# A change to a kernel

A Trainium2 kernel in Tile for eight cores. Each change is traced through the code before it is run; then its result is given, and at the end why.

## The inputs

From the reference program:

~~~python
kernel_name = 'mk_seq_preln_d1_jaxref_r4_fa48b6'
_drawn_inputs = setup_float32
def setup_float32(seed: int=0):
    np.random.seed(seed)
    _w = jnp.asarray
    def _L0_attn_setup():
        import jax, jax.numpy as jnp
        import numpy as np
        H = 16
        W = 128
        NEG = -1000000000.0
        key = jax.random.key(0)
        k1, k2 = jax.random.split(key)
        x = jax.random.normal(k1, (4, 1024, 256), dtype=jnp.float32)
        w_qkv = jax.random.normal(k2, (256, 768), dtype=jnp.float32) * 0.02
        return {'x': x, 'w_qkv': w_qkv}
    _L0_attn_in = _L0_attn_setup()
    def _L0_ffn_setup():
        import jax, jax.numpy as jnp
        import numpy as np
        ALPHA = 1.702
        LIMIT = 7.0
        K = 2
        key = jax.random.key(0)
        ks = jax.random.split(key, 4)
        B, S, H, E, I = (1, 256, 256, 8, 256)
        return {'hidden_states': jax.random.normal(ks[0], (B, S, H), jnp.float32), 'router_weight': jax.random.normal(ks[1], (E, H), jnp.float32), 'router_bias': jnp.zeros((E,), jnp.float32), 'gate_up_proj': jax.random.normal(ks[2], (E, H, 2 * I), jnp.float32) * 0.02, 'gate_up_bias': jnp.zeros((E, 2 * I), jnp.float32), 'down_proj': jax.random.normal(ks[3], (E, I, H), jnp.float32) * 0.02, 'down_bias': jnp.zeros((E, H), jnp.float32)}
    _L0_ffn_in = _L0_ffn_setup()
    _d = {'L0_attn_x': _L0_attn_in['x'], 'L0_attn_w_qkv': _L0_attn_in['w_qkv'], 'L0_ffn_router_weight': _L0_ffn_in['router_weight'], 'L0_ffn_router_bias': _L0_ffn_in['router_bias'], 'L0_ffn_gate_up_proj': _L0_ffn_in['gate_up_proj'], 'L0_ffn_gate_up_bias': _L0_ffn_in['gate_up_bias'], 'L0_ffn_down_proj': _L0_ffn_in['down_proj'], 'L0_ffn_down_bias': _L0_ffn_in['down_bias']}
    _x0 = _d['L0_attn_x']
    _d['L0_attn_x'] = jax.random.normal(jax.random.fold_in(jax.random.key(0), 1), (32, 512, 256), dtype=_x0.dtype)
    del _x0
    return _d
def setup_float32(seed=0):
    import zlib
    import numpy as np
    out = dict(_drawn_inputs(seed))
    spreads = {'L0_ffn_router_bias': (0.0, 2.0),
     'L0_ffn_gate_up_bias': (0.0, 0.439),
     'L0_ffn_down_bias': (0.0, 0.1)}
    factors = {'L0_attn_w_qkv': 2.871}
    for name, (base, spread) in spreads.items():
        noise = np.random.default_rng([zlib.crc32(name.encode()), seed]).standard_normal(out[name].shape)
        drawn = base * np.exp(spread * noise) if base else spread * noise
        out[name] = jnp.asarray(drawn.astype(out[name].dtype))
    for name, factor in factors.items():
        out[name] = (out[name] * factor).astype(out[name].dtype)
    return out
def setup_inputs():
    return {k: jnp.asarray(v).astype(jnp.bfloat16) for k, v in setup_float32(0).items()}
~~~

## The kernel

This version passes the check below. Parts that the changes do not touch are left out, as marked.

~~~python
import math
import ml_dtypes
import numpy as np
from concourse import bass, mybir
from concourse.libnrt import PhysicalAddress
from concourse.replica_groups import get_dma_mask_from_physical, logical_to_physical_core_id
BF = mybir.dt.bfloat16
FP16 = mybir.dt.float16
F32 = mybir.dt.float32
I32 = mybir.dt.int32
U32 = mybir.dt.uint32
U16 = mybir.dt.uint16
ACT = mybir.ActivationFunctionType
OP = mybir.AluOpType
AX = mybir.AxisListType
POOL = mybir.EngineType.Pool
NSEQ = 4
L = 512
NT = L // 128
D = 256
H = 16
NE = 8
BLOCKS = [[0, 1], [2, 3]]
NB = len(BLOCKS)
TS = 128
GT = 6
MAXB = max(len(b) for b in BLOCKS)
EPS = 1e-5
ALPHA = 1.702
LIMIT = 7.0
GLU_LIMIT = ALPHA * LIMIT / (1 + math.exp(-ALPHA * LIMIT))
SAFE = (1e-30, 1e20)
def input_shard_spec():
    return {}
def _consts():
# ... lines 36 to 42 left out
    groups = {
        "b": (np.float32, {
# ... lines 45 to 48 left out
            "iota": np.tile(p, (128, 1)),
            "iota8": np.tile(np.arange(8), (128, 1)),
        }),
        "h": (np.float32, {"spread": spread.reshape(128, 1024)}),
        "f": (np.float32, {
            "par": np.stack([(p // 16) % 2 == 0, (p // 16) % 2 == 1], 1),
            "iota8f": np.tile(np.arange(8), (128, 1)),
            "tstart": np.tile(np.arange(2 * MAXB * NT + NE - 1) * TS, (128, 1)),
# ... lines 57 to 61 left out
    for g, (_, c) in groups.items():
# ... lines 63 to 68 left out
def _phys(logical):
    return PhysicalAddress.from_phys(logical_to_physical_core_id(logical))
def plain(tc, ins, out):
    nc = tc.nc
    V, PE, A = nc.vector, nc.tensor, nc.scalar
# ... lines 74 to 77 left out
    ):
        def const(v, name):
            src = nc.inline_tensor(np.ascontiguousarray(v).astype(ml_dtypes.bfloat16))
            t = fw.tile(list(v.shape), BF, name=name)
            nc.sync.dma_start(out=t[:], in_=src[:, :])
            return t
        ident, ones = const(np.eye(128), "f_ident"), const(np.ones((1, 128)), "f_ones")
        iota8 = const(np.tile(np.arange(8.0), (128, 1)), "f_iota8")
        wqkv = fw.tile([128, 2, 768], BF, name="f_wqkv")
        nc.sync.dma_start(out=wqkv[:], in_=ins["L0_attn_w_qkv"][:, :].rearrange("(k p) f -> p k f", p=128))
        gu = fw.tile([128, 2, NE, 512], BF, name="f_gu")
        dn = fw.tile([128, 2, NE, D], BF, name="f_dn")
# ... lines 90 to 93 left out
        gub, dnb = fw.tile([1, NE, 512], BF, name="f_gub"), fw.tile([1, NE, D], BF, name="f_dnb")
        nc.sync.dma_start(out=gub[:], in_=ins["L0_ffn_gate_up_bias"][:, :].rearrange("(o e) f -> o e f", o=1))
        nc.sync.dma_start(out=dnb[:], in_=ins["L0_ffn_down_bias"][:, :].rearrange("(o e) f -> o e f", o=1))
        rb, rw = fw.tile([1, NE], BF, name="f_rb"), fw.tile([128, D], BF, name="f_rw")
# ... lines 98 to 100 left out
        rwT = fw.tile([128, 2, NE], BF, name="f_rwT")
        pt = fp.tile([128, 2, 128], BF, name="f_pr", tag="t")
        for k in range(2):
            PE.transpose(pt[:, k], rw[:, k * 128 : (k + 1) * 128], ident[:])
        V.tensor_copy(out=rwT[:], in_=pt[:, :, 0:NE])
        def normed_T(src, name):
            st, mv = fs.tile([128, NT, 6], F32, name="f_st"), fs.tile([128, NT, 2], F32, name="f_mv")
            xh = fs.tile([128, NT, D], BF, name="f_xh")
            res = fs.tile([128, 2, L], BF, name=name)
            sd = fs.tile([128, NT, 1], F32, name="f_sd")
# ... lines 111 to 116 left out
            for t in range(NT):
# ... lines 118 to 120 left out
                pt = fp.tile([128, 2, 128], BF, name="f_pt", tag="t")
# ... lines 122 to 125 left out
        with tc.For_i(0, nseq, 1) as i:
            x = fs.tile([128, NT, D], BF, name="f_x")
            nc.sync.dma_start(out=x[:], in_=x_in[bass.ds(i, 1)].rearrange("o (t p) d -> p (o t) d", p=128))
            xT = normed_T(x, "f_xT")
            v = fs.tile([128, NT, D], BF, name="f_v")
            for t in range(NT):
                pv = fp.tile([128, D], F32, name="f_pv", tag="a")
# ... lines 133 to 135 left out
            x1 = fs.tile([128, NT, D], F32, name="f_x1")
            V.tensor_copy(out=x1[:], in_=x[:])
            for h in range(H):
                qk = fs.tile([16, 2, L], BF, name="f_qk")
                for o in range(2):
                    pq = fp.tile([16, L], F32, name="f_pq", tag="a")
# ... lines 142 to 145 left out
                for n in range(NT):
                    k0, k1 = max(n - 1, 0), min(n + 2, NT)
                    w = (k1 - k0) * 128
                    sc = fp.tile([128, 384], F32, name="f_sc", tag="s")
                    PE.matmul(sc[:, 0:w], qk[:, 0, n * 128 : (n + 1) * 128], qk[:, 1, k0 * 128 : k1 * 128], start=True, stop=True)
                    mx = fs.tile([128, 1], F32, name="f_mx")
                    V.reduce_max(out=mx[:], in_=sc[:, 0:w], axis=AX.X)
                    V.tensor_scalar(out=mx[:], in0=mx[:], scalar1=-0.25, scalar2=None, op0=OP.mult)
                    pe = fs.tile([128, 384], BF, name="f_pe")
                    A.activation(out=pe[:, 0:w], in_=sc[:, 0:w], func=ACT.Exp, bias=mx[:], scale=0.25)
                    sm = fs.tile([128, 1], F32, name="f_sm")
                    V.reduce_sum(out=sm[:], in_=pe[:, 0:w], axis=AX.X)
                    V.reciprocal(out=sm[:], in_=sm[:])
                    pt = fp.tile([128, 3, 128], BF, name="f_pp", tag="t")
                    pT = fs.tile([128, 3, 128], BF, name="f_pT")
# ... lines 161 to 163 left out
                    pa = fp.tile([128, 16], F32, name="f_pa", tag="a")
# ... lines 165 to 169 left out
            pw = fs.tile([128, NT, NE], F32, name="f_pw")
            for t in range(NT):
                tok = slice(t * 128, (t + 1) * 128)
                pl = fp.tile([128, NE], F32, name="f_pl", tag="a")
# ... lines 174 to 176 left out
                lg, top = fs.tile([128, NE], F32, name="f_lg"), fs.tile([128, 8], F32, name="f_top")
                idx, idf = fs.tile([128, 8], U32, name="f_idx"), fs.tile([128, 8], F32, name="f_idf")
# ... lines 179 to 182 left out
                nm, ev = fs.tile([128, 1], F32, name="f_nm"), fs.tile([128, 8], F32, name="f_ev")
# ... lines 184 to 188 left out
                w2 = fs.tile([128, NE], F32, name="f_w2")
# ... lines 190 to 194 left out
            for t in range(NT):
                tok = slice(t * 128, (t + 1) * 128)
                for e in range(NE):
                    pg = fp.tile([128, 512], F32, name="f_pg", tag="s")
# ... lines 199 to 201 left out
                    gate, sg, up = (fs.tile([128, D], F32, name=f"f_{q}") for q in ("gate", "sg", "up"))
                    ac = fs.tile([128, D], BF, name="f_ac")
# ... lines 204 to 206 left out
                    V.tensor_scalar(out=up[:], in0=pg[:, 256:512], scalar1=-LIMIT, scalar2=LIMIT, op0=OP.max, op1=OP.min)
                    V.scalar_tensor_tensor(out=ac[:], in0=up[:], scalar=1.0, in1=gate[:], op0=OP.add, op1=OP.mult)
                    pt = fp.tile([128, 2, 128], BF, name="f_pc", tag="t")
                    acT = fs.tile([128, 2, 128], BF, name="f_acT")
                    for k in range(2):
                        PE.transpose(pt[:, k], ac[:, k * 128 : (k + 1) * 128], ident[:])
                    V.tensor_copy(out=acT[:], in_=pt[:])
                    py = fp.tile([128, D], F32, name="f_py", tag="a")
                    for k in range(2):
                        PE.matmul(py[:], acT[:, k], dn[:, k, e], start=k == 0, stop=False)
                    PE.matmul(py[:], ones[:], dnb[:, e], start=False, stop=True)
                    V.scalar_tensor_tensor(out=x1[:, t], in0=py[:], scalar=pw[:, t, e : e + 1], in1=x1[:, t], op0=OP.mult, op1=OP.add)
            ob = fs.tile([128, NT, D], BF, name="f_ob")
            V.tensor_copy(out=ob[:], in_=x1[:])
            nc.sync.dma_start(out=out[bass.ds(i, 1)].rearrange("o (t p) d -> p (o t) d", p=128), in_=ob[:])
def kernel(tc, ins, outs):
    from contextlib import ExitStack
    nc = tc.nc
    x_in, w_in = ins["L0_attn_x"], ins["L0_attn_w_qkv"]
    rw_in, rb_in = ins["L0_ffn_router_weight"], ins["L0_ffn_router_bias"]
    gu_in, gub_in = ins["L0_ffn_gate_up_proj"], ins["L0_ffn_gate_up_bias"]
    dn_in, dnb_in = ins["L0_ffn_down_proj"], ins["L0_ffn_down_bias"]
    out = outs[0]
    es = ExitStack()
    with es:
        P = lambda name, bufs=1: es.enter_context(tc.sbuf_pool(name=name, bufs=bufs))
# ... lines 233 to 244 left out
        ps_sc = es_sc.enter_context(tc.psum_pool(name="ps_sc", bufs=2))
        pid = nc.sync.partition_id()
        xs = [pers.tile([128, NT, D], BF, name=f"x{s}") for s in range(NSEQ)]
        def load_x(s):
            nc.sync.dma_start(
                out=xs[s][:],
                in_=x_in[bass.ds(pid * NSEQ + s, 1)].rearrange("o (t p) d -> p (o t) d", p=128),
            )
        load_x(0)
        cst = {}
        tables = _consts()
        def load_consts(g, dt, np_dt):
            off, table = tables[g]
            src = nc.inline_tensor(table.astype(np_dt))
            t = cpool.tile([128, table.shape[1]], dt, name=f"c_{g}")
            nc.scalar.dma_start(out=t[:], in_=src[:, :])
            for k, (o, n) in off.items():
                cst[k] = t[:, o : o + n]
        load_consts("b", BF, ml_dtypes.bfloat16)
        load_consts("f", F32, np.float32)
        wqkv = cpool.tile([128, 2, 768], BF, name="wqkv")
# ... lines 266 to 268 left out
        kz = [pers.tile([128, 2, 4, L], BF, name=f"kz{i}") for i in range(2)]
        for f in range(2):
            nc.vector.memset(kz[0][:, f], 0.0)
            nc.gpsimd.memset(kz[1][:, f], 0.0)
        mhalf = cpool.tile([128, NT, 1], F32, name="mhalf")
        nc.gpsimd.memset(mhalf[:], -0.5)
        for s in range(1, NSEQ):
            load_x(s)
        vaug = [pers.tile([128, H, 17], BF, name=f"vaug{i}") for i in range(NSEQ * NT)]
        wall = cpool.tile([128, NE, 1536], BF, name="wall")
        wgu = wall[:, :, 0:1024].rearrange("p e (k f) -> p e k f", k=2)
        wdn = wall[:, :, 1024:1536].rearrange("p e (k f) -> p e k f", k=2)
        dnb = cpool.tile([128, NE, D], BF, name="dnb")
        rwT = cpool.tile([128, 2, NE], BF, name="rwT")
        def load_router():
            rw = cpool.tile([128, D], BF, name="rw")
            nc.gpsimd.memset(rw[:], 0.0)
            nc.sync.dma_start(out=rw[0:NE], in_=rw_in[:, :])
            rlast = cpool.tile([128, 1], F32, name="rlast")
            nc.vector.tensor_copy(out=rlast[:], in_=rw[:, 255:256])
            nc.vector.tensor_scalar(out=rw[:], in0=rw[:], scalar1=rlast[:], scalar2=None, op0=OP.subtract)
            nc.sync.dma_start(out=rw[0:NE, 255:256], in_=rb_in[:].rearrange("(e o) -> e o", o=1))
            pt = ps_m.tile([128, 2, 128], BF, name="pt_rw", tag="m")
            for k in range(2):
                nc.tensor.transpose(pt[:, k], rw[:, k * 128 : (k + 1) * 128], ident)
            nc.vector.tensor_copy(out=rwT[:], in_=pt[:, :, 0:NE])
        def load_experts():
            load_consts("h", FP16, np.float16)
            for k in range(2):
                rows = slice(k * 128, (k + 1) * 128)
                nc.sync.dma_start(out=wgu[:, :, k], in_=gu_in[:, rows, :].rearrange("e p f -> p e f"))
                nc.sync.dma_start(out=wdn[:, :, k], in_=dn_in[:, rows, :].rearrange("e p f -> p e f"))
            gub = cpool.tile([NE, 512], BF, name="gub")
            nc.sync.dma_start(out=gub[:], in_=gub_in[:, :])
            nc.gpsimd.tensor_scalar(out=gub[:, 256:512], in0=gub[:, 256:512], scalar1=1.0, scalar2=None, op0=OP.add)
            for h in range(2):
                wlast = ygp.tile([128, 4, 512], BF, name="wlast", tag="yg")
                nc.sync.dma_start(
                    out=wlast[:],
                    in_=gu_in[4 * h : 4 * h + 4, 255:256, :].rearrange("e o f -> o e f").to_broadcast([128, 4, 512]),
                )
                for e in range(4):
                    nc.gpsimd.tensor_tensor(
                        out=wgu[:, 4 * h + e], in0=wgu[:, 4 * h + e],
                        in1=wlast[:, e : e + 1].to_broadcast([128, 2, 512]), op=OP.subtract,
                    )
            nc.gpsimd.dma_start(out=wgu[127:128, :, 1, :], in_=gub[:])
            nc.gpsimd.memset(dnb[:], 0.0)
            nc.sync.dma_start(
                out=dnb[0:2], in_=dnb_in[:, :].rearrange("(o e) f -> o e f", o=1).to_broadcast([2, NE, D])
            )
        x1 = xs
        x2T = [pers.tile([128, len(q) * L, 2], BF, name=f"x2T{b}") for b, q in enumerate(BLOCKS)]
        recs = pers.tile([128, NSEQ * NT, H], F32, name="recs")
        top = [
            [blk.tile([128, len(q) * NT, 8], dt, name=f"top{b}{n}") for n, dt in (("v", F32), ("i", U32))]
            for b, q in enumerate(BLOCKS)
        ]
        obuf = xs
        stage = [nc.dram_tensor(f"stage{s}", [128, 7, NT, D], BF)[:, :, :, :] for s in range(3)]
        stage += [pers.tile([128, 7, NT, D], BF, name=f"stage{s}") for s in range(3, NSEQ)]
        flag = pers.tile([128, 1], F32, name="flag")
        flags = pers.tile([128, 7, 1], F32, name="flags")
        NROW = NSEQ * NT * H
        nc.gpsimd.memset(flags[:], float(NROW))
        V = nc.vector
        def rsqrt_newton(out, v):
            shp = list(v.shape)
            y = small.tile(shp, F32, name="ny")
            a = small.tile(shp, F32, name="na")
            V.tensor_scalar(out=a[:].bitcast(I32), in0=v[:].bitcast(I32), scalar1=1, scalar2=None, op0=OP.arith_shift_right)
            V.tensor_scalar(
                out=y[:].bitcast(I32), in0=a[:].bitcast(I32), scalar1=-1.0, scalar2=float(0x5F3759DF), op0=OP.mult, op1=OP.add
            )
            for i in range(2):
                V.tensor_tensor(out=a[:], in0=y[:], in1=y[:], op=OP.mult)
                V.tensor_tensor(out=a[:], in0=a[:], in1=v[:], op=OP.mult)
                V.tensor_scalar(out=a[:], in0=a[:], scalar1=-0.5, scalar2=1.5, op0=OP.mult, op1=OP.add)
                V.tensor_tensor(out=out[:] if i else y[:], in0=y[:], in1=a[:], op=OP.mult)
        def layernorm(src, dst, urgent):
            st = small.tile([128, NT, 6], F32, name="st")
            mv = small.tile([128, NT, 2], F32, name="mv")
            for t in range(NT):
                nc.vector.bn_stats(out=st[:, t], in_=src[:, t])
            for t in range(NT):
                nc.vector.bn_aggr(out=mv[:, t], in_=st[:, t])
            rs = small.tile([128, NT, 1], F32, name="rs")
            ve = small.tile([128, NT, 1], F32, name="ve")
            nc.vector.tensor_scalar(out=ve[:], in0=mv[:, :, 1:2], scalar1=EPS, scalar2=None, op0=OP.add)
            if urgent:
                rsqrt_newton(rs, ve)
            else:
                nc.gpsimd.tensor_tensor(out=rs[:], in0=ve[:], in1=mhalf[:], op=OP.pow)
            for t in range(NT):
                (nc.vector if urgent else nc.gpsimd).tensor_scalar(
                    out=dst[:, t], in0=src[:, t], scalar1=mv[:, t, 0:1], scalar2=rs[:, t],
                    op0=OP.subtract, op1=OP.mult,
                )
        pre = {}
        def pre_attn(s):
            xh = seqp.tile([128, NT, D], BF, name="xh")
            layernorm(xs[s], xh, s == 0)
            yield 2
            pt = ps_m.tile([128, 2, L], BF, name="pt", tag="m")
            for k in range(2):
                for t in range(NT):
                    nc.tensor.transpose(pt[:, k, t * 128 : (t + 1) * 128], xh[:, t, k * 128 : (k + 1) * 128], ident)
                if k == 0:
                    yield 1
            xT = seqp.tile([128, 2, L], BF, name="xT")
            nc.vector.tensor_copy(out=xT[:], in_=pt[:])
            yield 2
            kT = seqp.tile([128, 2, L], BF, name="kT")
            qe = seqp.tile([128, 2, 2, L], BF, name="qe")
            for f in range(2):
                pk = ps_m.tile([128, L], F32, name="pk", tag="m")
                for k in range(2):
                    nc.tensor.matmul(pk[:], wqkv[:, k, 256 + f * 128 : 256 + (f + 1) * 128], xT[:, k], start=k == 0, stop=k == 1)
                nc.vector.tensor_copy(out=kT[:, f], in_=pk[:])
                for j in range(4):
                    rows = slice(32 * j, 32 * j + 32)
                    if s == 0:
                        nc.vector.tensor_copy(out=kz[0][rows, f, j], in_=kT[rows, f])
                    else:
                        nc.sync.dma_start(out=kz[s % 2][rows, f, j], in_=kT[rows, f])
                yield 1
                pq = ps_m.tile([128, L], F32, name="pq", tag="m")
                for k in range(2):
                    nc.tensor.matmul(pq[:], wqkv[:, k, f * 128 : (f + 1) * 128], xT[:, k], start=k == 0, stop=k == 1)
                if s > 1:
                    qs = seqp.tile([128, L], BF, name="qs", bufs=1)
                    nc.vector.tensor_copy(out=qs[:], in_=pq[:])
                for r in range(2):
                    if s == 0:
                        nc.scalar.activation(out=qe[:, f, r], in_=pq[:], func=ACT.Copy, scale=par[:, r : r + 1])
                    else:
                        (nc.gpsimd if s > 1 else nc.vector).tensor_scalar(
                            out=qe[:, f, r], in0=qs[:] if s > 1 else pq[:], scalar1=par[:, r : r + 1], scalar2=None, op0=OP.mult
                        )
                yield 1
            for t in range(NT):
                nc.gpsimd.memset(vaug[s * NT + t][:, :, 16:17], 1.0)
                pv = ps_m.tile([128, D], F32, name="pv", tag="m")
                for k in range(2):
                    nc.tensor.matmul(pv[:], xT[:, k, t * 128 : (t + 1) * 128], wqkv[:, k, 512:768], start=k == 0, stop=k == 1)
                nc.vector.tensor_copy(
                    out=vaug[s * NT + t][:, :, 0:16], in_=pv[:].rearrange("p (h e) -> p h e", h=H)
                )
                yield 1
            pre[s] = (kz[s % 2], qe)
        def q_range(kb):
            return max(kb - 1, 0), min(kb + 2, NT)
        ex, pa, todo = {}, {}, []
        def av(s, n, f, r):
            if (f, r) == (0, 0):
                pa[n] = ps_av.tile([128, H, 17], F32, name="pa")
# ... lines 425 to 433 left out
            if (f, r) == (1, 1):
                g = s * NT + n
                nc.vector.reciprocal(out=recs[:, g, :], in_=pa[n][:, :, 16])
                at = small.tile([128, H, 16], BF, name="at")
                nc.vector.tensor_tensor(
                    out=at[:], in0=pa[n][:, :, 0:16], in1=recs[:, g, :].unsqueeze(2).to_broadcast([128, H, 16]), op=OP.mult
                )
                nc.vector.tensor_tensor(
                    out=x1[s][:, n], in0=xs[s][:, n], in1=at[:].rearrange("p h e -> p (h e)"), op=OP.add
                )
        def av_next():
            if todo:
                av(*todo.pop(0))
        def attn(s):
            kz, qe = pre.pop(s)
            for kb in range(NT):
                a, b = q_range(kb)
                n = (b - a) * 128
                g = 4 if n == 256 else 2
                for f in range(2):
                    for r in range(2):
                        et = expp.tile([128, 4, 384], BF, name="et")
                        ex[s, kb, f, r] = et
                        for j0 in range(0, 4, g):
                            sc = ps_sc.tile([128, g, 1024 // g], F32, name="sc")
# ... lines 459 to 463 left out
                            nc.scalar.activation(
                                out=et[:, j0 : j0 + g, 0:n], in_=sc[:, :, 0:n], func=ACT.Exp, scale=0.25
                            )
                            if j0 == 0:
                                av_next()
                        todo.extend((s, m, f, r) for m in ([kb - 1] if kb else []))
                        yield
            todo.extend((s, NT - 1, f, r) for f in range(2) for r in range(2))
        def post(s):
            b, sb = next((b, q.index(s)) for b, q in enumerate(BLOCKS) if s in q)
            xh = seqp.tile([128, NT, D], BF, name="xh")
            layernorm(x1[s], xh, s == NSEQ - 1)
            nc.gpsimd.memset(xh[:, :, 255:256], 1.0)
            yield 5 if s == NSEQ - 1 else 8
            pt = ps_m.tile([128, 2, L], BF, name="pt", tag="m")
            for k in range(2):
                for t in range(NT):
                    nc.tensor.transpose(pt[:, k, t * 128 : (t + 1) * 128], xh[:, t, k * 128 : (k + 1) * 128], ident)
                if k == 0:
                    yield 1
            nc.vector.tensor_copy(
                out=x2T[b][:, sb * L : (sb + 1) * L, :], in_=pt[:].rearrange("p k t -> p t k")
            )
            yield 2
            pl = ps_m.tile([128, NT, NE], F32, name="pl", tag="m")
            for t in range(NT):
                for k in range(2):
                    o = sb * L + t * 128
                    nc.tensor.matmul(pl[:, t, :], x2T[b][:, o : o + 128, k], rwT[:, k, :], start=k == 0, stop=k == 1)
            lg = small.tile([128, NT, NE], F32, name="lg")
            nc.vector.tensor_copy(out=lg[:], in_=pl[:])
            for t in range(NT):
                g = sb * NT + t
                V.max(out=top[b][0][:, g], in_=lg[:, t])
                V.max_index(out=top[b][1][:, g], in_max=top[b][0][:, g], in_values=lg[:, t])
            if s == BLOCKS[b][-1]:
                yield from route(b)
        def sizes(b):
            ntb = len(BLOCKS[b]) * NT
            ntiles = 2 * ntb * 128 // TS + NE - 1
            return ntb, ntiles, -(-ntiles // GT) * GT
        def route(b):
            NTB, NTILES, NTILES_G = sizes(b)
            TB = NTB * 128
            vals, idx = top[b]
            ev = blk.tile([128, NTB, 8], F32, name=f"ev{b}")
            V.tensor_tensor(out=ev[:], in0=vals[:], in1=vals[:, :, 0:1].to_broadcast([128, NTB, 8]), op=OP.subtract)
            nc.scalar.activation(out=ev[:], in_=ev[:], func=ACT.Tanh, scale=0.5)
            den = blk.tile([128, NTB, 8], F32, name=f"den{b}")
            V.tensor_scalar(out=den[:], in0=ev[:], scalar1=-1.0, scalar2=1.0, op0=OP.mult, op1=OP.add)
            V.reciprocal(out=den[:], in_=den[:])
            V.scalar_tensor_tensor(out=ev[:], in0=ev[:], scalar=1.0, in1=den[:], op0=OP.add, op1=OP.mult)
            sm = blk.tile([128, NTB], F32, name=f"sm{b}")
            V.reduce_sum(out=sm[:], in_=ev[:], axis=AX.X)
            V.reciprocal(out=sm[:], in_=sm[:])
            pw = blk.tile([128, 2, NTB], F32, name=f"pw{b}")
# ... lines 520 to 523 left out
            m12 = blk.tile([128, 2, NTB, NE], F32, name=f"m12{b}")
# ... lines 525 to 529 left out
            mm = blk.tile([128, NTB, NE], BF, name=f"mm{b}")
            V.tensor_tensor(out=mm[:], in0=m12[:, 0], in1=m12[:, 1], op=OP.add)
            yield 3
            pr = ps_m.tile([128, NTB + 1, NE], F32, name="pr", tag="m")
            nc.tensor.matmul(pr[:, 0:NTB, :], upper, mm[:], start=True, stop=False, skip_group_check=True)
            for i in range(NTB):
                nc.tensor.matmul(
                    pr[:, i + 1 :, :], ones, mm[:, i : i + 1, :].to_broadcast([128, NTB - i, NE]),
                    start=False, stop=i == NTB - 1, skip_group_check=True,
                )
            ci = blk.tile([128, NE], I32, name=f"ci{b}")
            V.tensor_scalar(out=ci[:], in0=pr[:, NTB, :], scalar1=float(TS - 1), scalar2=None, op0=OP.add)
            sh = int(math.log2(TS))
            V.tensor_scalar(out=ci[:], in0=ci[:], scalar1=sh, scalar2=sh, op0=OP.arith_shift_right, op1=OP.logical_shift_left)
            cf = blk.tile([128, NE], F32, name=f"cf{b}")
            V.tensor_copy(out=cf[:], in_=ci[:])
            end = blk.tile([128, NE], F32, name=f"end{b}")
            zero8 = blk.tile([128, NE], F32, name=f"zero8{b}")
            nc.gpsimd.memset(zero8[:], 0.0)
            V.tensor_tensor_scan(out=end[:], data0=cf[:], data1=zero8[:], initial=0.0, op0=OP.add, op1=OP.add)
            beg = blk.tile([128, NE], F32, name=f"beg{b}")
            V.tensor_tensor(out=beg[:], in0=end[:], in1=cf[:], op=OP.subtract)
            rk = blk.tile([128, NTB, NE], F32, name=f"rk{b}")
            V.tensor_tensor(out=rk[:], in0=pr[:, 0:NTB, :], in1=beg[:].unsqueeze(1).to_broadcast([128, NTB, NE]), op=OP.add)
            sl = blk.tile([128, 2, NTB, NE], F32, name=f"sl{b}")
            for k in range(2):
                V.tensor_tensor(out=sl[:, k], in0=m12[:, k], in1=rk[:], op=OP.mult)
            slot = blk.tile([128, 2 * NTB], F32, name=f"slot{b}")
            V.reduce_sum(out=slot[:], in_=sl[:].rearrange("p k t e -> p (k t) e"), axis=AX.X)
            cmp = blk.tile([1, NTILES, NE], F32, name=f"cmp{b}")
# ... lines 560 to 563 left out
            te = blk.tile([1, NTILES], F32, name=f"te{b}")
            V.reduce_sum(out=te[:], in_=cmp[:], axis=AX.X)
            tei = blk.tile([1, NTILES], I32, name=f"tei{b}")
            V.tensor_scalar(out=tei[:], in0=te[:], scalar1=float(NE - 1), scalar2=None, op0=OP.min)
            sloti = blk.tile([128, 2 * NTB], I32, name=f"sloti{b}")
            V.tensor_copy(out=sloti[:], in_=slot[:])
            rt = blk.tile([128, 2, 2 * NTB], I32, name=f"rt{b}")
            V.tensor_scalar(out=rt[:, 0], in0=sloti[:], scalar1=TS - 1, scalar2=None, op0=OP.bitwise_and)
            V.tensor_scalar(out=rt[:, 1], in0=sloti[:], scalar1=sh, scalar2=None, op0=OP.arith_shift_right)
            rtf = blk.tile([128, 2, 2 * NTB], BF, name=f"rtf{b}")
            V.tensor_copy(out=rtf[:], in_=rt[:])
            ohr = blk.tile([128, 2 * NTB, TS], FP16, name="ohr")
# ... lines 576 to 579 left out
            oht = blk.tile([128, 2 * NTB, NTILES_G], FP16, name="oht")
# ... lines 581 to 584 left out
            rhs = blk.tile([128, 2 * NTB, 2, NTILES_G], FP16, name="rhs")
# ... lines 586 to 593 left out
            )
            yield 6 if late else 7
            pi = ps_m.tile([128, 2, NTILES_G], F32, name="pi", tag="m")
            for q in range(2 * NTB):
                nc.tensor.matmul(pi[:], ohr[:, q], rhs[:, q], start=q == 0, stop=q == 2 * NTB - 1)
            tv = blk.tile([128, 2, NTILES_G], F32, name=f"tv{b}")
            V.tensor_copy(out=tv[:], in_=pi[:])
            v, pslot = tv[:, 0], tv[:, 1]
            ta = blk.tile([128, NTILES_G], F32, name=f"ta{b}")
            V.scalar_tensor_tensor(out=ta[:], in0=v, scalar=-1.0, in1=v, op0=OP.mult, op1=OP.max)
            tok = blk.tile([128, NTILES_G], F32, name=f"tok{b}")
            V.tensor_scalar(out=tok[:], in0=ta[:], scalar1=-1.0, scalar2=0.0, op0=OP.add, op1=OP.max)
            tokh = blk.tile([128, NTILES_G], FP16, name=f"tokh{b}")
            V.tensor_scalar(out=tokh[:], in0=tok[:], scalar1=float(TB - 1), scalar2=None, op0=OP.min)
            yield 2
            pgi = ps_m.tile([128, 8, NTILES_G], F32, name="pgi", tag="m")
            for c in range(8):
                nc.tensor.matmul(pgi[:, c], cst["spread"][:, c * 128 : (c + 1) * 128], tokh[:], start=True, stop=True)
            gi = blk.tile([128, NTILES_G * TS // 16], U16, name=f"gi{b}")
            V.tensor_copy(out=gi[:].rearrange("p (t c) -> p c t", c=8), in_=pgi[:])
            second = blk.tile([128, NTILES_G], F32, name=f"second{b}")
            V.tensor_scalar(out=second[:], in0=v, scalar1=0.0, scalar2=float(TB), op0=OP.is_lt, op1=OP.mult)
            none = blk.tile([128, NTILES_G], F32, name=f"none{b}")
            V.tensor_scalar(out=none[:], in0=v, scalar1=0.0, scalar2=float(4 * TB), op0=OP.is_equal, op1=OP.mult)
            V.scalar_tensor_tensor(out=ta[:], in0=ta[:], scalar=-1.0, in1=second[:], op0=OP.add, op1=OP.add)
            dest = blk.tile([128, NTILES_G], I32, name=f"dest{b}")
            V.tensor_tensor(out=dest[:], in0=ta[:], in1=none[:], op=OP.add)
            routed[b] = tei, dest, pslot, gi
            gather(b, 0)
        routed, scatters, ydram, late = {}, {}, {}, []
        xg = {}
        def gather(b, g):
            gi = routed[b][3]
            xg[b, g] = xgp.tile([128, GT * TS], U32, name="xg")
            nc.gpsimd.indirect_copy(
                out=xg[b, g][:], data=x2T[b][:].rearrange("p t k -> p (t k)").bitcast(U32),
                idxs=gi[:, g * GT * TS // 16 : (g + 1) * GT * TS // 16], i_know_this_is_slow=True,
            )
        def experts(b):
            NTB, NTILES, NTILES_G = sizes(b)
            TB = NTB * 128
            tei, dest, pslot, _ = routed[b]
            ydram[b] = nc.dram_tensor(f"y_rows{b}", [2 * TB, D], BF)
# ... lines 637 to 639 left out
            def gate_up(j):
                g, gj = divmod(j, GT)
                if (gj == 0 and (b, g) not in xg) or (gj == 1 and (g + 1) * GT < NTILES):
                    gather(b, g if gj == 0 else g + 1)
                xv = xg[b, g][:].bitcast(BF).rearrange("p (t k) -> p t k", k=2)
                e = nc.values_load(
                    tei[0:1, j : j + 1], engines={mybir.EngineType.PE}, min_val=0, max_val=NE - 1,
                    skip_runtime_bounds_check_because="a count of experts, clamped to NE - 1",
                )
                pg = psum["pg"].tile([128, 512], F32, name="pg")
# ... lines 650 to 655 left out
                th = moe.tile([128, D], BF, name="th", bufs=5)
                nc.scalar.activation(out=th[:], in_=gate, func=ACT.Silu, scale=ALPHA)
                uc = moe.tile([128, D], BF, name="uc", bufs=5)
                V.tensor_scalar(out=uc[:], in0=up, scalar1=1.0 - LIMIT, scalar2=1.0 + LIMIT, op0=OP.max, op1=OP.min)
                ac = moe.tile([128, 2, 128], BF, name="ac", bufs=5)
                last["ac"] = V.scalar_tensor_tensor(
                    out=ac[:].rearrange("p c t -> p (c t)"), in0=th[:], scalar=GLU_LIMIT, in1=uc[:], op0=OP.min, op1=OP.mult
                ).ins
                return e, ac
            def transpose(e, ac):
                pt = ps_m.tile([128, 2, 128], BF, name="pt_ac", tag="m")
                for k in range(2):
                    nc.tensor.transpose(pt[:, k], ac[:, k], ident)
                act = moe.tile([128, 2, 128], BF, name="act")
                nc.scalar.activation(out=act[:], in_=pt[:], func=ACT.Copy)
                return e, act
            def down(j, e, act):
                py = ps_m.tile([128, D], F32, name="py", tag="m")
                nc.tensor.matmul(py[:], rowb, bflat[:, bass.ds(e * 256, 256)], start=True, stop=False)
                for k in range(2):
                    nc.tensor.matmul(
                        py[:], act[:, k], wflat[:, bass.ds(e * 1536 + (1024 + k * 256), 256)], start=False, stop=k == 1
                    )
                y = late[0].tile([128, D], BF, name="y")
                nc.scalar.activation(out=y[:], in_=py[:], func=ACT.Copy, scale=pslot[:, j : j + 1])
                sc = nc.gpsimd.indirect_dma_start(
                    out=yd[:, :], out_offset=bass.IndirectOffsetOnAxis(ap=dest[:].bitcast(U32)[:, j : j + 1], axis=0),
                    in_=y[:], in_offset=None, bounds_check=2 * TB - 1, oob_is_err=False,
                )
                for one in scat:
                    tc.declare_no_dep(sc.ins, one, reason="rows are distinct")
                scat.append(sc.ins)
            gu, tr = {}, {}
            for j in range(NTILES + 3):
# ... lines 690 to 693 left out
                if 0 <= j - 3:
                    down(j - 3, *tr.pop(j - 3))
                yield
        last = {}
        def behind(inst, other):
            tc.add_manual_dep(
                inst, other.name,
                mybir.DependencyInfo(mybir.DependencyClass.NoSync, mybir.DependencyReason.DATA), reason="order",
            )
        def combine(b):
            src = ydram[b][:, :].rearrange("(k t p) d -> p k t d", k=2, p=128)
            for sb, s in enumerate(BLOCKS[b]):
                yg = ygp.tile([128, 2, NT, D], BF, name="yg", tag="yg")
                for k in range(2):
                    ld = nc.sync.dma_start(out=yg[:, k], in_=src[:, k, sb * NT : (sb + 1) * NT])
                    for one in scatters[b]:
                        tc.add_manual_dep(
                            ld.ins, one.name,
                            mybir.DependencyInfo(mybir.DependencyClass.Sync, mybir.DependencyReason.DATA), reason="rows",
                        )
                for k in range(2):
                    last["add"] = V.tensor_tensor(out=xs[s][:], in0=xs[s][:], in1=yg[:, k], op=OP.add).ins
                    behind(last["add"], last["ac"])
        with tc.collective(replica_groups=[list(range(8))], shared_outs=[t[:] for t in stage] + [flags[:]], sems=NSEQ + 1) as cc:
            def check_rows():
                cl = blk.tile([128, NSEQ * NT, H], F32, name="cl")
                V.tensor_scalar(out=cl[:], in0=recs[:], scalar1=SAFE[0], scalar2=SAFE[1], op0=OP.max, op1=OP.min)
                V.tensor_tensor(out=cl[:], in0=cl[:], in1=recs[:], op=OP.is_equal)
                V.reduce_sum(out=flag[:], in_=cl[:].rearrange("p g h -> p (g h)"), axis=AX.X)
            def unsafe_rows():
                low = small.tile([128, 1], F32, name="low")
                red = V.tensor_reduce(out=low[:], in_=flags[:, :, 0], axis=AX.X, op=OP.min)
                behind(red.ins, last["add"])
                V.tensor_tensor(out=low[:], in0=low[:], in1=flag[:], op=OP.min)
                bad = small.tile([128, 1], BF, name="bad")
                V.tensor_scalar(out=bad[:], in0=low[:], scalar1=NROW - 0.5, scalar2=None, op0=OP.is_lt)
                pb = ps_m.tile([1, 1], F32, name="pb", tag="m")
                nc.tensor.matmul(pb[:], bad[:], ones[:, 0:1], start=True, stop=True)
                badi = blk.tile([1, 1], I32, name="badi")
                V.tensor_copy(out=badi[:], in_=pb[:])
                return nc.values_load(badi[0:1, 0:1], min_val=0, max_val=128)
            def send(b):
                for arm in tc.SwitchCoreId([POOL], n=128):
                    r = arm.logical % 8
                    base = arm.logical - r
                    if r:
                        to = _phys(base)
                        for s in BLOCKS[b]:
                            cc.remote_dma(
                                stage[s][:, r - 1], obuf[s][:], remote_sem=cc.sems[s], pid=to.pnc, routing_id=to.rid,
                                dma_engine_mask=get_dma_mask_from_physical(arm.pa.phys, to.phys),
                            )
                        if b == 0:
                            cc.remote_dma(
                                flags[:, r - 1], flag[:], remote_sem=cc.sems[NSEQ], pid=to.pnc, routing_id=to.rid,
                                dma_engine_mask=get_dma_mask_from_physical(arm.pa.phys, to.phys),
                            )
                    elif b == 0:
                        cc.wait_entry_barrier(synchronizes=[t[:] for t in stage] + [flags[:]])
            def collect(b):
                for arm in tc.SwitchCoreId([POOL], n=128):
                    r = arm.logical % 8
                    base = arm.logical - r
                    if r == 0:
                        n = sum(
                            get_dma_mask_from_physical(_phys(base + q).phys, arm.pa.phys).bit_count() for q in range(1, 8)
                        )
                        for s in BLOCKS[b]:
                            cc.wait_inc(cc.sems[s], n, acquire=[stage[s][:]])
                        if b == 0:
                            cc.wait_inc(cc.sems[NSEQ], n, acquire=[flags[:]])
                for s in BLOCKS[b]:
                    for q in range(8):
                        nc.sync.dma_start(
                            out=out[NSEQ * q + s].rearrange("(t p) d -> p t d", p=128),
                            in_=stage[s][:, q - 1] if q else obuf[s][:], cond=(pid == 0), cond_hint=True,
                        )
            def run(gen):
                for _ in gen:
                    pass
            step, waiting = [0], []
            def later(gen, start, urgent=False):
                waiting.append([step[0] + start, gen, urgent])
            def tick():
                for one in [w for w in waiting if w[0] <= step[0]]:
                    with tc.high_priority() if one[2] else ExitStack():
                        delay = next(one[1], None)
                    if delay is None:
                        waiting.remove(one)
                    else:
                        one[0] = step[0] + delay
                step[0] += 1
            in_order = lambda: tc.manual_schedule(engines={mybir.EngineType.PE})
            psum = {}
            with in_order():
                with tc.high_priority():
                    run(pre_attn(0))
                load_router()
                for s in range(NSEQ):
                    if s + 1 < NSEQ:
                        later(pre_attn(s + 1), 0)
                    if s:
# ... lines 796 to 809 left out
                es_exp.close()
                late.append(es.enter_context(tc.sbuf_pool(name="late", bufs=16)))
                later(post(NSEQ - 1), 0, True)
                tick()
                for _ in e0:
                    tick()
                while waiting:
                    tick()
                e1 = experts(1)
                for _ in range(10):
                    next(e1)
                check_rows()
                combine(0)
            send(0)
            with in_order():
                run(e1)
            collect(0)
            combine(1)
            send(1)
            unsafe = unsafe_rows()
            collect(1)
    with tc.If(unsafe > 0):
        plain(tc, ins, out)
~~~

## The check

Each version is built for the chip and then run in the instruction-level simulator with its race detector on. The run must end, and the outputs must be finite and agree with the reference within bounds. A version can fail by a data race, a semaphore race, a deadlock, NaN or inf, wrong values, a read of memory that it has not written, or a refusal by the build. The simulator fills memory that was never written with NaN and refuses most reads of bytes that still belong to an earlier tile. Tile gives a tile its slot at its first write; tiles of one tag take their slots in the order in which the code first writes them, while other ready work may be reordered; a deadlock over slots is found when the kernel is built. The race detector takes semaphore waits and drains, with what follows from them, as order. Queue order serves between TensorE's matmuls and transposes, except in the row-tile case below; on another engine it does not order a compute instruction's write after an earlier compute instruction's read, whatever the distance. It also counts as data races, when nothing orders them, two engines on one PSUM bank and 32-partition quadrant, reads included; two matmuls from different row tiles of one tiling mode into one bank and quadrant; and two Pool instructions in which different Q7 cores both read or both write the same 16 partitions, the cores being counted from each operand's start partition. A wait on an engine's compute instruction covers its earlier compute instructions. Most reads of SBUF or PSUM bytes last written under another tensor's name are refused, padding included.

## Change 1, to the kernel above

~~~diff
--- before.py
+++ after.py
@@ -345,7 +345,7 @@
                 V.tensor_tensor(out=a[:], in0=a[:], in1=v[:], op=OP.mult)
                 V.tensor_scalar(out=a[:], in0=a[:], scalar1=-0.5, scalar2=1.5, op0=OP.mult, op1=OP.add)
                 V.tensor_tensor(out=out[:] if i else y[:], in0=y[:], in1=a[:], op=OP.mult)
-        def layernorm(src, dst, urgent):
+        def layernorm(src, dst, urgent, by):
             st = small.tile([128, NT, 6], F32, name="st")
             mv = small.tile([128, NT, 2], F32, name="mv")
             for t in range(NT):
@@ -360,14 +360,14 @@
             else:
                 nc.gpsimd.tensor_tensor(out=rs[:], in0=ve[:], in1=mhalf[:], op=OP.pow)
             for t in range(NT):
-                (nc.vector if urgent else nc.gpsimd).tensor_scalar(
+                by.tensor_scalar(
                     out=dst[:, t], in0=src[:, t], scalar1=mv[:, t, 0:1], scalar2=rs[:, t],
                     op0=OP.subtract, op1=OP.mult,
                 )
         pre = {}
         def pre_attn(s):
             xh = seqp.tile([128, NT, D], BF, name="xh")
-            layernorm(xs[s], xh, s == 0)
+            layernorm(xs[s], xh, s == 0, nc.gpsimd if s in (1, 3) else V)
             yield 2
             pt = ps_m.tile([128, 2, L], BF, name="pt", tag="m")
             for k in range(2):
@@ -472,18 +472,20 @@
         def post(s):
             b, sb = next((b, q.index(s)) for b, q in enumerate(BLOCKS) if s in q)
             xh = seqp.tile([128, NT, D], BF, name="xh")
-            layernorm(x1[s], xh, s == NSEQ - 1)
+            layernorm(x1[s], xh, False, V)
             nc.gpsimd.memset(xh[:, :, 255:256], 1.0)
-            yield 5 if s == NSEQ - 1 else 8
+            yield 5
             pt = ps_m.tile([128, 2, L], BF, name="pt", tag="m")
             for k in range(2):
                 for t in range(NT):
                     nc.tensor.transpose(pt[:, k, t * 128 : (t + 1) * 128], xh[:, t, k * 128 : (k + 1) * 128], ident)
                 if k == 0:
                     yield 1
-            nc.vector.tensor_copy(
-                out=x2T[b][:, sb * L : (sb + 1) * L, :], in_=pt[:].rearrange("p k t -> p t k")
-            )
+            to, src = x2T[b][:, sb * L : (sb + 1) * L, :], pt[:].rearrange("p k t -> p t k")
+            if s == NSEQ - 1:
+                nc.scalar.activation(out=to, in_=src, func=ACT.Copy)
+            else:
+                V.tensor_copy(out=to, in_=src)
             yield 2
             pl = ps_m.tile([128, NT, NE], F32, name="pl", tag="m")
             for t in range(NT):
@@ -705,7 +707,7 @@
             for sb, s in enumerate(BLOCKS[b]):
                 yg = ygp.tile([128, 2, NT, D], BF, name="yg", tag="yg")
                 for k in range(2):
-                    ld = nc.sync.dma_start(out=yg[:, k], in_=src[:, k, sb * NT : (sb + 1) * NT])
+                    ld = (nc.scalar if b == NB - 1 else nc.sync).dma_start(out=yg[:, k], in_=src[:, k, sb * NT : (sb + 1) * NT])
                     for one in scatters[b]:
                         tc.add_manual_dep(
                             ld.ins, one.name,
@@ -717,13 +719,14 @@
         with tc.collective(replica_groups=[list(range(8))], shared_outs=[t[:] for t in stage] + [flags[:]], sems=NSEQ + 1) as cc:
             def check_rows():
                 cl = blk.tile([128, NSEQ * NT, H], F32, name="cl")
-                V.tensor_scalar(out=cl[:], in0=recs[:], scalar1=SAFE[0], scalar2=SAFE[1], op0=OP.max, op1=OP.min)
+                first = V.tensor_scalar(out=cl[:], in0=recs[:], scalar1=SAFE[0], scalar2=SAFE[1], op0=OP.max, op1=OP.min)
+                behind(first.ins, last["ac"])
                 V.tensor_tensor(out=cl[:], in0=cl[:], in1=recs[:], op=OP.is_equal)
                 V.reduce_sum(out=flag[:], in_=cl[:].rearrange("p g h -> p (g h)"), axis=AX.X)
             def unsafe_rows():
                 low = small.tile([128, 1], F32, name="low")
                 red = V.tensor_reduce(out=low[:], in_=flags[:, :, 0], axis=AX.X, op=OP.min)
-                behind(red.ins, last["add"])
+                behind(red.ins, last["ac"])
                 V.tensor_tensor(out=low[:], in0=low[:], in1=flag[:], op=OP.min)
                 bad = small.tile([128, 1], BF, name="bad")
                 V.tensor_scalar(out=bad[:], in0=low[:], scalar1=NROW - 0.5, scalar2=None, op0=OP.is_lt)
@@ -763,7 +766,7 @@
                         if b == 0:
                             cc.wait_inc(cc.sems[NSEQ], n, acquire=[flags[:]])
                 for s in BLOCKS[b]:
-                    for q in range(8):
+                    for q in (1, 2, 3, 4, 5, 6, 7, 0):
                         nc.sync.dma_start(
                             out=out[NSEQ * q + s].rearrange("(t p) d -> p t d", p=128),
                             in_=stage[s][:, q - 1] if q else obuf[s][:], cond=(pid == 0), cond_hint=True,
@@ -816,17 +819,18 @@
                 while waiting:
                     tick()
                 e1 = experts(1)
-                for _ in range(10):
+                for i in range(10):
                     next(e1)
-                check_rows()
+                    if i == 4:
+                        check_rows()
                 combine(0)
             send(0)
             with in_order():
                 run(e1)
             collect(0)
+            unsafe = unsafe_rows()
             combine(1)
             send(1)
-            unsafe = unsafe_rows()
             collect(1)
     with tc.If(unsafe > 0):
         plain(tc, ins, out)
~~~

### Trace

1. The hunks in order:
   - `layernorm` takes `by`, the engine of the four scale steps. The flag `urgent` now only chooses between `rsqrt_newton` and the Pool `pow`.
   - `pre_attn` passes Pool for s = 1, 3 and Vector for s = 0, 2.
   - `post` passes `False, V` and yields 5 for every s. For s = 3 the copy of `pt` into `x2T[1]` moves to ScalarE.
   - `combine(1)` loads `yg` from the ScalarE queue.
   - `check_rows` gets an order edge, and `unsafe_rows` takes `last["ac"]` in place of `last["add"]`.
   - `collect` sends q = 0 last.
   - `check_rows()` moves to i == 4, and `unsafe_rows()` moves ahead of `combine(1)`.

2. `layernorm`, s = 2 and every post: `ve` is written by Vector, `rs` by Pool (`nc.gpsimd.tensor_tensor(... in1=mhalf[:], op=OP.pow)`), and Vector then reads `rs[:, t]`. Is the crossing ordered? `rs`, `ve`, `mv` and `xh` are all pool tiles, so each producer/consumer pair has a tracked dependency and a semaphore. `rs[:, t]` and `mv[:, t, 0:1]` are both F32 [128,1] pointer scalars, as the Trainium skill's VectorE page asks of two scalars in one instruction. `mhalf` is memset before any `pre_attn(1)`, and post(3) now reads it too. s = 0 still goes by Newton on Vector with `by` = V. All operands are SBUF and start at partition 0, so the same-quadrant rule holds.

3. `nc.gpsimd.memset(xh[:, :, 255:256], 1.0)` follows the four scale writes, now on Vector for every s. This is a cross-engine write-after-write on the same tile, so a wait is made. The transposes read `xh` after both. For posts 0 to 2 the old pair was Pool after Pool; the new one is Pool after Vector.

4. `yield 5` for posts 0 to 2. Does the earlier position create a slot cycle in the hand-ordered PE stream? `xh` is first written before the first yield, so the order of `xh` tiles is unchanged. What moves is `pt` (tag "m"), then `pl`, and for b = 0 the route tiles, by three ticks. `pt` is held over one tick, between k = 0 and k = 1. `pre_attn`, begun at offset 0, holds its own `pt` at ticks 2 and 3, writes pk/pq at 5 to 8, and pv at 9 to 12; each of those is filled and evacuated between two yields. The start of post is in the left-out lines. Its input needs the last four `av` calls of the previous sequence, which `av_next` takes one per `j0 == 0`, so by the printed queue it should not start before roughly tick 4, and its `pt` then falls near 9, beside pv. That is two live "m" tiles, one short-lived. No third held tile appears. The middle trip, post(1) followed by `route(0)`, only moves `pr`, `pi` and `pgi` earlier; each is written and evacuated without a yield in between. `routed[0]` is set earlier relative to `experts(0)`.

5. ScalarE copy for s = 3: the input is a bf16 PSUM view [128, 512, 2], the output bf16 SBUF `x2T[1][:, 512:1024, :]`. Is it legal? The PSUM page of the Trainium skill lets ScalarE read PSUM in any dtype at element alignment; the output is SBUF, so the 4-byte write rule does not apply. Element counts are 1024 on both sides. The reader matmuls and the gather take their dependency on `x2T[1]` from the new writer. PE cannot reuse the bank of `pt` before this read releases it.

6. `combine(1)` on the ScalarE queue: the load waits for each `scatters[1]` entry through a `Sync` manual dependency. Can ScalarE stand at that wait while a scatter needs ScalarE? Each scatter needs its `y`, a ScalarE activation. The load depends on all of those scatters, so a dependency-respecting order puts every `y` activation ahead of it on ScalarE. It may also wait for a `yg` slot, released by Vector adds of `combine(0)`, whose loads are on sync and whose scatters are long issued. The chain goes one way. Completion comes from a DMA semaphore, so moving the issuing engine loses no ordering against the Vector adds.

7. `check_rows` at i == 4: are `recs` and `last["ac"]` present? `post(3)` and the whole of `e0` have ended, so all 16 `recs[:, g, :]` rows have been written, each under the name `recs`, and `last["ac"]` exists from `experts(0)` at the least. The edge goes from an earlier Vector instruction to a later one, and `last["ac"]` needs nothing that `check_rows` writes or reads, so it closes no cycle here. `flag` is written before `send(0)` reads it.

8. `unsafe_rows` ahead of `combine(1)`: `flags` is acquired in `collect(0)` by `cc.wait_inc(cc.sems[NSEQ], n, acquire=[flags[:]])`, which stays in front. The `flag` read is also already written. Suspicion: the order edge now names `last["ac"]`, so might Vector be put at `red` before the `combine(0)` adds, which `send(0)` on Pool needs? `red` depends on the acquire in `collect(0)`, traced after `send(0)` on Pool; `send(0)` reads `obuf[s]`, which is `xs[s]`, written by those adds. An order that follows the dependencies has adds, send, acquire, `red`. The `combine(1)` adds may fall on either side of `red`, with no return path into it.

9. Across cores: core 0's Vector, and every engine taking `values_load(badi...)`, may now stand until the other seven have sent block 0 and flags. Do those sends need anything from core 0 after that point? The root's barrier wait sits in its own `send(0)`, ahead of `collect(0)`. The others' `send(0)` needs their own block 0 and `flag`, and nothing that core 0 does after that point. Core 0's `send(1)` has no remote work (`elif b == 0`), and the others' `send(1)` does not wait on core 0's unsafe test. The semaphores for s = 2, 3 are waited for later with unchanged counts.

10. The register of `unsafe` now lives across `combine(1)` and `send(1)` besides `collect(1)`; the old code already held it over a `SwitchCoreId` block, and `send(1)` adds another, one after the other. `pb` takes an "m" bank after all of `e1`; Vector evacuates it by `V.tensor_copy(out=badi[:], in_=pb[:])`. `last["add"]` is still set by `combine` though `unsafe_rows` no longer uses it.

11. `collect` with q = (1..7, 0): the eight targets `out[NSEQ * q + s]` are disjoint, and q = 0 still selects `obuf[s]`. Pure reordering of reads, each with its acquire or its add as a dependency.

12. Weighing: no fault was found that is certain or even possible from the printed lines. The riskiest new access is Vector's read of `flags` without the order behind the combine add; the acquire in `collect(0)`, after `send(0)`, closes it. What remains uncertain is the earlier `pt` of posts 0 to 2 among unseen launch lines and bank counts. The forecast is a pass.

Verdict before the run: it passes the check (chance of passing: 87 in 100).

### Result

The version passed the check.

## Why change 1 passed

A near version failed with a data race:

~~~text
concourse.bass_interp.WorkerRaceCondition: Worker process crashed during simulation: 1 (exit code 1)
Worker 1 raised bass_rust.RaceCondition: Multi-core race on flags_184: prior op issued by core 5, current op issued by core 0 (detected on core 0)
READ(flags_184) without proper synchronization with prior op WRITE(flags_184) that updates collective_4_88 to 8, but this READ only waited on collective_4_88 >= 0.
[cut]
~~~

From that version to this one:

~~~diff
--- before.py
+++ after.py
@@ -828,6 +828,6 @@
             with in_order():
                 run(e1)
+            collect(0)
             unsafe = unsafe_rows()
-            collect(0)
             combine(1)
             send(1)
~~~

One place where this change could break was the read of `flags` that moved ahead of `combine(1)`. `flags` on core 0 is filled by the seven other cores through `cc.remote_dma(flags[:, r - 1], flag[:], remote_sem=cc.sems[NSEQ], ...)`. On core 0 the count is announced only in `collect(0)`, by `cc.wait_inc(cc.sems[NSEQ], n, acquire=[flags[:]])`. That call executes nothing: it makes this core's later reads of `flags` wait for the count. So `V.tensor_reduce(out=low[:], in_=flags[:, :, 0], ...)` is safe only if `unsafe_rows()` is traced after `collect(0)`, as it is here.

The near version differs in that order alone: `unsafe_rows()` stood before `collect(0)`. Its read had no count to wait for, and the message says so: a remote write to `flags_184` by core 5 raises `collective_4_88` to 8, while core 0's read "only waited on collective_4_88 >= 0".

The deciding rule is the settled one that, of the accesses to the acquired buffers, only later ones wait; the message shows it at work. The local `flag` operand is ordered too: `check_rows()` writes it before `unsafe_rows()` reads it, as a tracked tile dependency.

On a chip. No chip run of this version is shown, and a pass in the simulator leaves that open.

The trace in hindsight. The forecast was right. Step 8 decided it: "`flags` is acquired in `collect(0)`" and the acquire "stays in front".

Step 8 treats the acquire, "traced after `send(0)` on Pool", as a step in the order "adds, send, acquire, `red`", and step 12 leans on its place "after `send(0)`"; `cc.wait_inc` itself runs nothing on Pool by default. Vector's read itself waits for the count, and that is what closes the race on `flags`. Step 7 says "`post(3)` and the whole of `e0` have ended" supports `check_rows`; that holds, by `for _ in e0` and `while waiting`.

Step 4 rested on left-out launch lines and an unprinted bank count for tag "m"; the pass settles that the build finds no slot deadlock there.

To carry over. When a read of a buffer filled by other cores is moved, check that it is still traced after the `cc.wait_inc` whose `acquire=` names that buffer, because, of the accesses to it, only later ones wait for the count.
